# A change to a kernel

A Trainium2 kernel in raw Bass. Each change is traced through the code before it is run; then its result is given, and at the end why.

## The inputs

From the reference program:

~~~python
kernel_name = 'mk_macaron_d2_jaxref_r8_9ea596'
~~~

The reference program's inputs, by name, type and shape:

~~~text
L0_attn_x: float32 [32, 256, 128]
L0_attn_w_qkv: float32 [384, 128]
L0_attn_w_proj: float32 [128, 128]
L0_attn_b_proj: float32 [128]
L0_ffn_W_r: float32 [128, 128]
L0_ffn_W_k: float32 [128, 128]
L0_ffn_W_v: float32 [128, 128]
L0_ffn_mu_r: float32 [128]
L0_ffn_mu_k: float32 [128]
L1_attn_W_qkv: float32 [128, 3072]
L1_attn_b_qkv: float32 [3072]
L1_attn_W_out: float32 [1024, 128]
L1_attn_b_out: float32 [128]
L1_ffn_weight: float32 [128, 128]
L1_ffn_alpha: float32 [1]
L1_ffn_bias: float32 [128]
~~~

## The kernel

This version passes the check below. Parts that the changes do not touch are left out, as marked.

~~~python
from contextlib import ExitStack
import numpy as np
import concourse.bass as bass
from concourse import mybir
F32 = mybir.dt.float32
F32R = mybir.dt.float32r
ALU = mybir.AluOpType
ACT = mybir.ActivationFunctionType
AX_X = mybir.AxisListType.X
P = 128
NB, S, C = 32, 256, 128
J = S // P
H, D = 16, 64
PAIRS = H // 2
G = 2
HG = H // G
PG = PAIRS // G
VW = 96
ATTN0_SCALE = float(1.0 / np.sqrt(8.0).astype(np.float32))
EPS = 1e-5
LOAD = 4
class Step:
    def __init__(self, half, parity):
        self.half, self.parity = half, parity
    def back(self, lag):
        n = self.parity - lag
        return Step(self.half + (n - n % 2) // 2, n % 2)
    @property
    def n(self):
        return self.half * 2 + self.parity
    def within(self, count):
        return not isinstance(self.half, int) or 0 <= self.n < count
def run_steps(eng, count, lag, step):
    for t in range(lag):
        step(Step(t // 2, t % 2))
    with eng.Fori(lag // 2, count // 2) as half:
        step(Step(half, 0))
        step(Step(half, 1))
    for t in range(count, count + lag):
        step(Step(t // 2, t % 2))
def wait(eng, sem, value):
    if isinstance(value, int) and value <= 0:
        return
    eng.wait_ge(sem, value)
def macaron_kernel(nc, x_in, w_qkv0, w_proj0, b_proj0, W_r, W_k, W_v, mu_r, mu_k,
                   W_qkv1, b_qkv1, W_out1, b_out1, w_tern, alpha, bias_tern, pos_t, x_out):
    ctx = ExitStack()
    with ctx:
        def sb(name, shape, dt=F32):
            return ctx.enter_context(nc.sbuf_tensor(name, shape, dt))
        def sem(name):
            return ctx.enter_context(nc.semaphore(name))
# ... lines 53 to 61 left out
        WQ, WK, WV, WP, FR, FK, FV, TW = range(8)
# ... lines 63 to 73 left out
        banks = [ctx.enter_context(nc.psum_tensor(f"bank{i}", [P, 512], F32)) for i in range(8)]
        def halves(b, w=C):
            return banks[b][:, 0:J * w].rearrange("p (j c) -> p j c", j=J)
        block_entry = sem("consts_ready")
        loaded = [sem(f"x_loaded{i}") for i in range(NB // LOAD)]
        stored = sem("x_stored")
        w_loaded = sem("w_loaded")
        bias_loaded = sem("bias_loaded")
        ident_zeroed = sem("ident_zeroed")
        wT_ready = sem("wT_ready")
        w_ready = sem("w_ready")
        chain = sem("dve_chain")
        ln_var = sem("ln_var")
        ln_std = sem("ln_std")
        ln_ready = sem("ln_ready")
        tern_sum = sem("tern_sum")
        xin_v = x_in.rearrange("b (p j) c -> p b (j c)", j=J)
        xout_v = x_out.rearrange("b (p j) c -> p b (j c)", j=J)
# ... lines 92 to 94 left out
        def chained(dve, ins):
            chain_count[0] += 1
            ins.then_inc(chain, 1)
            dve.wait_ge(chain, chain_count[0])
        def setup_sync(sp):
            def load_x(b):
                sp.dma_start(x_flat[:, b:b + LOAD, :], xin_v[:, b:b + LOAD, :]).then_inc(loaded[b // LOAD], 16)
# ... lines 102 to 115 left out
        N_WDMA = 1 + 5 + 2 + 1
        N_BDMA = 3 * J
        def setup_pool(pool):
            pool.memset(ident[:, :], 0.0).then_inc(ident_zeroed, 1)
            pool.wait_ge(ident_zeroed, 1)
            pool.affine_select(out=ident[:, :], in_=ident[:, :], compare_op=ALU.not_equal, fill=1.0, base=0,
                               pattern=[[-1, P]], channel_multiplier=1).then_inc(block_entry, 1)
            pool.memset(xT[:, :, 0:1], 0.0).then_inc(block_entry, 1)
            pool.memset(ones[:, :], 1.0).then_inc(block_entry, 1)
        def setup_pe(pe):
            pe.wait_ge(w_loaded, 16 * N_WDMA)
            pe.wait_ge(block_entry, 3)
            for k in range(8):
                mm = pe.transpose(banks[k // 4][:, (k % 4) * P:(k % 4 + 1) * P], w_raw[:, k, :], ident[:, :])
            mm.then_inc(wT_ready, 1)
            pe.wait_ge(tern_sum, 1)
            pe.matmul(banks[2][:, 0:1], ones[:, :], tern[:, 0:1], start=True, stop=True).then_inc(tern_sum, 1)
        def setup_dve(dve):
            def stats_of(seqs):
                for b in seqs:
                    if b % LOAD == 0:
                        dve.wait_ge(loaded[b // LOAD], 16)
                    for j in range(J):
                        dve.bn_stats(stats[:, b * J + j, :], x[:, b, j, :]).then_inc(chain, 1)
                        chain_count[0] += 1
# ... lines 141 to 166 left out
        N_WREADY = 7
# ... lines 168 to 191 left out
        def layer_consts_act(act, k):
            act.wait_ge(ln_var, k + 1)
            act.activation(rstd[:, :], lnt[:, 0, :], ACT.Sqrt).then_inc(ln_std, 1)
        def normalise(eng, out, n):
            for j in range(J):
                at = n * J + j
                ins = eng.tensor_scalar(out[:, j, :], x_chunks[:, bass.ds(at, 1), :].rearrange("p o c -> p (o c)"),
                                        rstd[:, bass.ds(at, 1)], nbias[:, bass.ds(at, 1)], ALU.mult, ALU.add)
            return ins
        def add_stats(dve, n, sems):
            for j in range(J):
                at = n * J + j
                dve.bn_stats(stats[:, bass.ds(at, 1), :].rearrange("p o s -> p (o s)"),
                             x_chunks[:, bass.ds(at, 1), :].rearrange("p o c -> p (o c)")).then_inc(sems, 1)
        def seq(n):
            return x[:, bass.ds(n, 1), :, :].rearrange("p o j c -> p (o j) c")
        def ffn_layer(layer):
            names = "xn_ready t_ready xT_ready k_ready r_ready relu_ready gate_ready kact_ready kv_ready gated updated stats".split()
            q = {n: sem(f"f{layer}_{n}") for n in names}
            LAG = 6
            T_BANK, K_BANK, R_BANK, KV_BANK = (0, 1), (2, 3), (4, 5), (6, 7)
            PROJECT, VALUE, GATE, UPDATE = 1, 2, 3, 4
            def pool(eng):
                pass
            def pe(eng):
                if layer == 0:
                    eng.wait_ge(w_ready, N_WREADY)
                def step(t):
                    k = t.back(PROJECT)
                    if k.within(NB):
                        s = k.parity
                        eng.wait_ge(q["xT_ready"], k.n + 1)
                        wait(eng, q["relu_ready"], k.n - 1)
                        eng.matmul(banks[K_BANK[s]][:, 0:S], wk_now[:, :], xT[:, s, 1:1 + S], start=True, stop=False)
                        eng.matmul(banks[K_BANK[s]][:, 0:S], wk_prev[:, :], xT[:, s, 0:S], start=False,
                                   stop=True).then_inc(q["k_ready"], 1)
                    v = t.back(VALUE)
                    if v.within(NB):
                        s = v.parity
                        eng.wait_ge(q["kact_ready"], v.n + 1)
                        wait(eng, q["gated"], v.n - 1)
                        for j in range(J):
                            mm = eng.matmul(halves(KV_BANK[s])[:, j, :], kact[:, s, j::J], wT[:, FV, :],
                                            start=True, stop=True)
                        mm.then_inc(q["kv_ready"], 1)
                    if t.within(NB):
                        eng.wait_ge(q["xn_ready"], t.n + 1)
                        wait(eng, q["xT_ready"], t.n - 1)
                        for j in range(J):
                            mm = eng.transpose(halves(T_BANK[t.parity])[:, j, :], xn[:, t.parity, j, :], ident[:, :])
                        mm.then_inc(q["t_ready"], 1)
                    if k.within(NB):
                        s = k.parity
                        wait(eng, q["gate_ready"], k.n - 1)
                        for j in range(J):
                            eng.matmul(halves(R_BANK[s])[:, j, :], xT[:, s, 1 + j::J], wr_now[:, :],
                                       start=True, stop=False)
                            mm = eng.matmul(halves(R_BANK[s])[:, j, :], xT[:, s, j:S:J], wr_prev[:, :],
                                            start=False, stop=True)
                        mm.then_inc(q["r_ready"], 1)
                run_steps(eng, NB, LAG, step)
            def act(eng):
                layer_consts_act(eng, layer)
                def step(t):
                    if t.within(NB):
                        s = t.parity
                        eng.wait_ge(q["t_ready"], t.n + 1)
                        wait(eng, q["r_ready"], t.n - 1)
                        eng.copy(xT[:, s, 1:1 + S].rearrange("c (p j) -> c j p", j=J),
                                 halves(T_BANK[s])).then_inc(q["xT_ready"], 1)
                    k = t.back(PROJECT)
                    if k.within(NB):
                        s = k.parity
                        eng.wait_ge(q["k_ready"], k.n + 1)
                        wait(eng, q["kact_ready"], k.n - 1)
                        eng.activation(relu[:, s, :], banks[K_BANK[s]][:, 0:S], ACT.Relu).then_inc(q["relu_ready"], 1)
                        eng.wait_ge(q["r_ready"], k.n + 1)
                        wait(eng, q["gated"], k.n - 1)
                        eng.activation(gate[:, s, :, :], halves(R_BANK[s]), ACT.Sigmoid).then_inc(q["gate_ready"], 1)
                run_steps(eng, NB, LAG, step)
            def dve(eng):
                def step(t):
                    if t.within(NB):
                        wait(eng, q["t_ready"], t.n - 1)
                        normalise(eng, xn[:, t.parity], t.n).then_inc(q["xn_ready"], 1)
                    u = t.back(UPDATE)
                    if u.within(NB):
                        eng.wait_ge(q["gated"], u.n + 1)
                        eng.tensor_tensor(seq(u.n), seq(u.n), branch[:, u.parity, :, :],
                                          ALU.add).then_inc(q["updated"], 1)
                    g = t.back(GATE)
                    if g.within(NB):
                        s = g.parity
                        eng.wait_ge(q["kv_ready"], g.n + 1)
                        eng.wait_ge(q["gate_ready"], g.n + 1)
                        wait(eng, q["updated"], g.n - 1)
                        eng.tensor_tensor(branch[:, s, :, :], halves(KV_BANK[s]), gate[:, s, :, :],
                                          ALU.mult).then_inc(q["gated"], 1)
                    if u.within(NB):
                        eng.wait_ge(q["updated"], u.n + 1)
                        add_stats(eng, u.n, q["stats"])
                    k = t.back(PROJECT)
                    if k.within(NB):
                        s = k.parity
                        eng.wait_ge(q["relu_ready"], k.n + 1)
                        wait(eng, q["kv_ready"], k.n - 1)
                        eng.tensor_tensor(kact[:, s, :], relu[:, s, :], relu[:, s, :],
                                          ALU.mult).then_inc(q["kact_ready"], 1)
# ... lines 300 to 303 left out
        def tile(at, shape):
            n = int(np.prod(shape))
            v = work[:, at * 2 * S:at * 2 * S + n]
            names = "abcd"[:len(shape)]
            sizes = {k: d for k, d in zip(names[1:], shape[1:])}
            return v.rearrange(f"p ({' '.join(names)}) -> p {' '.join(names)}", **sizes)
# ... lines 310 to 320 left out
        def attn0_layer(layer):
            names = ("xn_ready t_ready xT_ready qk_ready qk_copied v_ready v_copied s_ready max_ready bias_ready "
                     "exp_ready den_ready pT_ready pT_copied o_ready o_copied y_ready updated stats xb_ready").split()
            q = {n: sem(f"a{layer}_{n}") for n in names}
            LAG = 8
            T_BANK, QK_BANK, V_BANK, PT_BANK, O_BANK, Y_BANK, S_BANK = 0, 1, 2, 3, 4, 5, (6, 7)
            TO_CHANNELS, QK, VALUES, SOFTMAX, TURN, WEIGH, OUTPUT = 1, 2, 3, 3, 4, 5, 6
            def pool(eng):
                eng.wait_ge(ln_ready, layer + 1)
                def step(t):
                    if t.within(NB):
                        eng.wait_ge(q["xn_ready"], t.n + 1)
                        eng.tensor_tensor(seq(t.n), seq(t.n), bproj_b[:, :, :], ALU.add).then_inc(q["xb_ready"], 1)
                run_steps(eng, NB, LAG, step)
            def pe(eng):
                def step(t):
# ... lines 337 to 346 left out
                    if o.within(NB):
                        s = o.parity
                        eng.wait_ge(q["pT_copied"], o.n + 1)
                        eng.wait_ge(q["v_copied"], o.n + 1)
                        wait(eng, q["o_copied"], o.n)
                        for j in range(J):
                            for c in range(J):
# ... lines 354 to 365 left out
                    if y.within(NB):
                        eng.wait_ge(q["o_copied"], y.n + 1)
                        wait(eng, q["updated"], y.n)
                        for j in range(J):
# ... lines 370 to 373 left out
                    if r.within(NB):
                        s = r.parity
                        eng.wait_ge(q["exp_ready"], J * (r.n + 1))
                        wait(eng, q["pT_copied"], r.n)
                        for c in range(J):
# ... lines 379 to 388 left out
                    if a.within(NB):
                        s = a.parity
                        eng.wait_ge(q["qk_copied"], a.n + 1)
                        wait(eng, q["exp_ready"], J * (a.n - 1))
                        for j in range(J):
                            mm = eng.matmul(halves(S_BANK[s], S)[:, j, :], qk[:, s, 0, j * P:(j + 1) * P],
# ... lines 395 to 397 left out
            def act(eng):
                layer_consts_act(eng, layer)
                def step(t):
                    a = t.back(QK)
                    if a.within(NB):
                        s = a.parity
                        eng.wait_ge(q["qk_ready"], a.n + 1)
                        wait(eng, q["s_ready"], a.n - 1)
                        eng.copy(qk[:, s, :, :], halves(QK_BANK, S)).then_inc(q["qk_copied"], 1)
                    x_ = t.back(TO_CHANNELS)
                    if x_.within(NB):
                        eng.wait_ge(q["t_ready"], x_.n + 1)
                        wait(eng, q["v_ready"], x_.n - 1)
                        eng.copy(xT[:, x_.parity, 1:1 + S].rearrange("c (p j) -> c j p", j=J),
                                 halves(T_BANK)).then_inc(q["xT_ready"], 1)
                    v = t.back(VALUES)
                    if v.within(NB):
                        eng.wait_ge(q["v_ready"], v.n + 1)
                        wait(eng, q["o_ready"], v.n - 1)
                        eng.copy(vrow[:, v.parity, :, :], halves(V_BANK)).then_inc(q["v_copied"], 1)
                    e = t.back(SOFTMAX)
                    if e.within(NB):
                        s = e.parity
                        eng.wait_ge(q["bias_ready"], e.n + 1)
                        wait(eng, q["pT_ready"], e.n - 1)
                        wait(eng, q["den_ready"], e.n - 1)
                        for j in range(J):
                            eng.activation(prob[:, s, j, :], halves(S_BANK[s], S)[:, j, :], ACT.Exp,
                                           bias=nmax_s[:, s, j:j + 1], scale=ATTN0_SCALE,
                                           accum_out=den[:, s, j:j + 1]).then_inc(q["exp_ready"], 1)
                run_steps(eng, NB, LAG, step)
            def dve(eng):
                def step(t):
                    o = t.back(WEIGH)
                    if o.within(NB):
                        s = o.parity
                        eng.wait_ge(q["den_ready"], o.n + 1)
                        eng.wait_ge(q["o_ready"], o.n + 1)
                        wait(eng, q["y_ready"], o.n - 1)
                        eng.tensor_tensor(orow[:, s, :, :], halves(O_BANK),
                                          rden[:, s, :].unsqueeze(2).to_broadcast([P, J, C]),
                                          ALU.mult).then_inc(q["o_copied"], 1)
                    if t.within(NB):
                        wait(eng, q["t_ready"], t.n - 1)
                        normalise(eng, xn[:, t.parity], t.n).then_inc(q["xn_ready"], 1)
                    r = t.back(TURN)
                    if r.within(NB):
                        eng.wait_ge(q["pT_ready"], r.n + 1)
                        wait(eng, q["o_ready"], r.n - 1)
                        eng.tensor_copy(probT[:, r.parity, :, :], halves(PT_BANK, S)).then_inc(q["pT_copied"], 1)
                    a = t.back(QK)
                    if a.within(NB):
                        eng.wait_ge(q["s_ready"], a.n + 1)
                        eng.tensor_reduce(nmax[:, a.parity, :], halves(S_BANK[a.parity], S), AX_X, ALU.max,
                                          negate=True).then_inc(q["max_ready"], 1)
                    e = t.back(SOFTMAX)
                    if e.within(NB):
                        eng.wait_ge(q["exp_ready"], J * (e.n + 1))
                        wait(eng, q["o_copied"], e.n - 1)
                        eng.reciprocal(rden[:, e.parity, :], den[:, e.parity, :]).then_inc(q["den_ready"], 1)
                    y = t.back(OUTPUT)
                    if y.within(NB):
                        eng.wait_ge(q["y_ready"], y.n + 1)
                        eng.wait_ge(q["xb_ready"], y.n + 1)
                        eng.tensor_tensor(seq(y.n), seq(y.n), halves(Y_BANK), ALU.add).then_inc(q["updated"], 1)
                        eng.wait_ge(q["updated"], y.n + 1)
                        add_stats(eng, y.n, q["stats"])
                    if a.within(NB):
                        eng.wait_ge(q["max_ready"], a.n + 1)
                        wait(eng, q["exp_ready"], J * (a.n - 1))
                        eng.tensor_scalar(nmax_s[:, a.parity, :], nmax[:, a.parity, :], ATTN0_SCALE, None,
                                          ALU.mult).then_inc(q["bias_ready"], 1)
                run_steps(eng, NB, LAG, step)
                eng.wait_ge(q["stats"], J * NB)
            return pool, pe, act, dve
        def tern_layer(layer, last):
            names = "xn_ready t_ready xT_ready y_ready updated stats xb_ready".split()
            q = {n: sem(f"t{layer}_{n}") for n in names}
            LAG = 6
            def pool(eng):
                eng.wait_ge(ln_ready, layer + 1)
                def step(t):
                    if t.within(NB):
                        eng.wait_ge(q["xn_ready"], t.n + 1)
                        eng.tensor_tensor(seq(t.n), seq(t.n), btern_b[:, :, :], ALU.add).then_inc(q["xb_ready"], 1)
                run_steps(eng, NB, LAG, step)
            def pe(eng):
                def step(t):
                    if t.within(NB):
                        eng.wait_ge(q["xn_ready"], t.n + 1)
                        wait(eng, q["xT_ready"], t.n - 1)
                        for j in range(J):
                            mm = eng.transpose(halves(t.parity)[:, j, :], xn[:, t.parity, j, :], ident[:, :])
                        mm.then_inc(q["t_ready"], 1)
                    k = t.back(1)
                    if k.within(NB):
                        s = k.parity
                        eng.wait_ge(q["xT_ready"], k.n + 1)
                        wait(eng, q["updated"], k.n - 1)
                        for j in range(J):
                            mm = eng.matmul(halves(2 + s)[:, j, :], xT[:, s, 1 + j * P:1 + (j + 1) * P], wT[:, TW, :],
                                            start=True, stop=True)
                        mm.then_inc(q["y_ready"], 1)
                run_steps(eng, NB, LAG, step)
            def act(eng):
                layer_consts_act(eng, layer)
                def step(t):
                    if t.within(NB):
                        eng.wait_ge(q["t_ready"], t.n + 1)
                        wait(eng, q["y_ready"], t.n - 1)
                        eng.copy(xT[:, t.parity, 1:1 + S], banks[t.parity][:, 0:S]).then_inc(q["xT_ready"], 1)
                run_steps(eng, NB, LAG, step)
            def dve(eng):
                def step(t):
                    if t.within(NB):
                        wait(eng, q["t_ready"], t.n - 1)
                        normalise(eng, xn[:, t.parity], t.n).then_inc(q["xn_ready"], 1)
                    d = t.back(3)
                    if not last and d.within(NB):
                        eng.wait_ge(q["updated"], d.n + 1)
                        add_stats(eng, d.n, q["stats"])
                    u = t.back(2)
                    if u.within(NB):
                        eng.wait_ge(q["y_ready"], u.n + 1)
                        eng.wait_ge(q["xb_ready"], u.n + 1)
                        eng.tensor_tensor(seq(u.n), seq(u.n), halves(2 + u.parity), ALU.add).then_inc(q["updated"], 1)
                run_steps(eng, NB, LAG, step)
                if not last:
                    eng.wait_ge(q["stats"], J * NB)
            def sync(eng):
                if last:
                    for b in range(0, NB, LOAD):
                        eng.wait_ge(q["updated"], b + LOAD)
                        eng.dma_start(xout_v[:, b:b + LOAD, :], x_flat[:, b:b + LOAD, :]).then_inc(stored, 16)
                    eng.wait_ge(stored, 16 * (NB // LOAD))
            return pool, pe, act, dve, sync
        wqk_hi = sb("wqk_hi", [P, 2, H * D], F32R)
        wqk_lo = sb("wqk_lo", [P, 2, H * D], F32R)
        wv_hi = sb("wv_hi", [P, H * D], F32R)
        wv_lo = sb("wv_lo", [P, H * D], F32R)
        wout = sb("wout", [P, PAIRS, C])
        bqk = sb("bqk", [P, 2, PAIRS])
        bv_b = sb("bv_b", [P, H * D])
        pos = sb("pos", [P, S])
        x_hi = sb("x_hi", [P, 2, S], F32R)
        x_lo = sb("x_lo", [P, 2, S], F32R)
        qk_parts = sb("qk_parts", [P, 2, 4, PAIRS, S], F32R)
        q_twice = qk_parts[:, :, 0, :, :]
        q_rest = qk_parts[:, :, 3, :, :]
        k_ones = qk_parts[:, :, 1, :, :]
        k_parts = qk_parts[:, :, 2, :, :]
        k_sum = sb("k_sum", [P, 2, S])
        v1 = sb("v1", [P, J, H, VW])
        nm1 = sb("nm1", [P, 2, 2 * J])
        m_rows = sb("m_rows", [2 * J, 2, P], F32R)
        p1 = sb("p1", [P, 2, 2, J, S])
        rden1 = sb("rden1", [P, 2, 2, J])
        o1 = tile(0, [J, H, D])
        o1T = tile(4, [PAIRS, S])
        w1_raw = v1[:, :, :, :].rearrange("p j h w -> p (j h w)")
        assert J * H * VW == 3 * H * D
        w1_loaded = sem("w1_loaded")
        w1_scaled = sem("w1_scaled")
        w1_hi = sem("w1_hi")
        w1_lo = sem("w1_lo")
        attn1_zeroed = sem("attn1_zeroed")
        bqk_scaled = sem("bqk_scaled")
        def attn1_setup_sync(sp):
            sp.dma_start(w1_raw[:, :], W_qkv1[:, :]).then_inc(w1_loaded, 16)
            sp.dma_start(wout[:, :, :], W_out1.rearrange("(i p) e -> p i e", p=P)).then_inc(w1_loaded, 16)
            sp.dma_start(pos[0:D, :], pos_t).then_inc(w1_loaded, 16)
            sp.dma_start(pos[D:P, :], pos_t).then_inc(w1_loaded, 16)
            for i in range(2):
                for pr in range(PAIRS):
                    at = i * H * D + pr * P
                    sp.dma_start(bqk[:, i, pr:pr + 1],
                                 b_qkv1[at:at + P].rearrange("(c o) -> c o", o=1)).then_inc(w1_loaded, 16)
            sp.dma_start(bv_b[:, :], b_qkv1[2 * H * D:3 * H * D].rearrange("(o c) -> o c", o=1)
                         .to_broadcast([P, H * D])).then_inc(w1_loaded, 16)
        N_W1DMA = 4 + 2 * PAIRS + 1
        def attn1_setup_act(act):
            act.wait_ge(w1_loaded, 16 * N_W1DMA)
            act.activation(bqk[:, 0, :], bqk[:, 0, :], ACT.Copy, scale=0.125).then_inc(bqk_scaled, 1)
            act.activation(w1_raw[:, 0:H * D], w1_raw[:, 0:H * D], ACT.Copy, scale=0.125).then_inc(w1_scaled, 1)
            act.wait_ge(w1_scaled, 1)
            act.copy(wqk_hi[:, :, :].rearrange("p z c -> p (z c)"), w1_raw[:, 0:2 * H * D]).then_inc(w1_hi, 1)
            act.copy(wv_hi[:, :], w1_raw[:, 2 * H * D:]).then_inc(w1_hi, 1)
        def attn1_setup_pool(pool):
            for tile in (q_rest, k_ones):
                for par in range(2):
                    pool.memset(tile[:, par].bitcast(F32), 0.0).then_inc(attn1_zeroed, 1)
            pool.wait_ge(attn1_zeroed, 4)
            pool.memset(k_ones[D:D + 1, 0, :, :].bitcast(F32), 1.0).then_inc(attn1_zeroed, 1)
            pool.wait_ge(attn1_zeroed, 5)
            pool.memset(k_ones[0:1, 1, :, :].bitcast(F32), 1.0).then_inc(attn1_zeroed, 1)
            pool.wait_ge(attn1_zeroed, 6)
            pool.wait_ge(w1_hi, 1)
            pool.tensor_tensor(wqk_lo[:, :, :].rearrange("p z c -> p (z c)"), w1_raw[:, 0:2 * H * D],
                               wqk_hi[:, :, :].rearrange("p z c -> p (z c)").bitcast(F32),
                               ALU.subtract).then_inc(w1_lo, 1)
            pool.wait_ge(w1_hi, 2)
            pool.tensor_tensor(wv_lo[:, :], w1_raw[:, 2 * H * D:], wv_hi[:, :].bitcast(F32),
                               ALU.subtract).then_inc(w1_lo, 1)
            pool.wait_ge(w1_lo, 2)
            pool.memset(v1[:, :, :, D:VW], 1.0).then_inc(attn1_zeroed, 1)
        def wait_attn1_ready(eng):
            eng.wait_ge(attn1_zeroed, 7)
            eng.wait_ge(w1_lo, 2)
            eng.wait_ge(bqk_scaled, 1)
        class Pair:
            def __init__(self, b, odd, pr):
                self.b, self.odd, self.pr = b, odd, pr
                self.n = b * PAIRS + pr
                self.slot = pr % 2
            def back(self, lag):
                seqs = (lag - self.pr + PAIRS - 1) // PAIRS if lag > self.pr else 0
                return Pair(self.b - seqs, (self.odd + seqs) % 2, (self.pr - lag) % PAIRS)
            @property
            def exists(self):
                return not isinstance(self.b, int) or 0 <= self.b < NB
        def run_pairs(eng, step):
            for b in (0, 1):
                for pr in range(PAIRS):
                    step(Pair(b, b, pr))
            with eng.Fori(1, NB // 2 - 1) as half:
                for odd in (0, 1):
                    for pr in range(PAIRS):
                        step(Pair(half * 2 + odd, odd, pr))
            for b in (NB - 2, NB - 1, NB):
                for pr in range(PAIRS):
                    step(Pair(b, b % 2, pr))
        MISC_USES = [(0, 1, "turn", 0, 1), (1, 0, "turn", 1, 1), (1, 1, "values", 0, 0), (2, 0, "values", 1, 0),
                     (3, 0, "turn", 2, 1), (4, 0, "tokens", 0, -1), (5, 0, "turn", 3, 1), (5, 1, "values", 2, 0),
                     (6, 0, "values", 3, 0), (6, 1, "output", 0, 1), (7, 0, "output", 1, 1), (7, 1, "output", 2, 1)]
        OUT_LAST = 2
        def misc_use(t, place):
            for pr, at, what, part, back in MISC_USES:
                if (pr, at) == (t.pr, place):
                    b = t.b - back
                    if not isinstance(b, int) or 0 <= b < NB:
                        return what, part, b
            return None
        def misc_before(t, place):
            k = [u[:2] for u in MISC_USES].index((t.pr, place))
            b = t.b
            while True:
                k -= 1
                if k < 0:
                    k, b = len(MISC_USES) - 1, b - 1
                if isinstance(b, int) and b < 0:
                    return "tokens", 0, 0
                _, _, what, part, back = MISC_USES[k]
                if not isinstance(b, int) or 0 <= b - back < NB:
                    return what, part, b - back
        def attn1_layer(layer):
            names = ("xn_ready t_ready x_hi_ready x_lo_ready k_ready q_ready q_hi_ready "
                     "q_lo_ready k_sum_ready k_hi_ready k_lo_ready v_ready v_copied max_scored max_ready mT_ready "
                     "mT_copied m_placed scores_ready exp_ready pv_ready rden_ready o_copied oT_ready oT_copied "
                     "y_ready updated stats xb_ready").split()
            q = {n: sem(f"b_{n}") for n in names}
            again_placed = [sem(f"b_again_placed{i}") for i in range(4)]
            Q_BANK, K_BANK, MAX_BANK, MISC, S_BANK, O_BANK = 0, 1, 2, 3, (4, 5), (6, 7)
            HALF = (slice(0, D), slice(D, P))
            VG = J * G
            TG = PAIRS // 2
            SPLIT_Q, MAXIMA, SCORES, WEIGH_ODD = 1, 3, 4, 5
            def o_pair(slot):
                return banks[O_BANK[slot]][:, 0:2 * J * VW].rearrange("p (h j w) -> p h j w", h=2, j=J)
            def pe(eng):
                def scores(u, par):
                    if par == 0:
                        eng.wait_ge(q["m_placed"], 32 * (u.n + 1))
                        eng.wait_ge(q["q_lo_ready"], 2 * (u.n + 1))
                    wait(eng, q["exp_ready"], 2 * u.n + par - 1)
                    for c in range(J):
                        keys = slice(c * P, (c + 1) * P)
                        out = halves(S_BANK[par], S)[:, c, :]
                        eng.matmul(out, k_parts[:, par, u.pr, keys], q_twice[:, par, u.pr, :], start=True, stop=False)
                        mm = eng.matmul(out, k_ones[:, par, u.pr, keys], q_rest[:, par, u.pr, :],
                                        start=False, stop=True)
                    mm.then_inc(q["scores_ready"], 1)
                def project(u, z):
                    if z == 1 and u.pr == 0:
                        eng.wait_ge(q["x_lo_ready"], u.b + 1)
                    wait(eng, q["k_sum_ready"] if z else q["q_lo_ready"], u.n if z else 2 * u.n)
                    cols = slice(u.pr * P, (u.pr + 1) * P)
                    out = banks[K_BANK if z else Q_BANK][:, 0:S]
                    eng.matmul(out, wqk_hi[:, z, cols], x_hi[:, u.odd, :], start=True, stop=False)
                    eng.matmul(out, wqk_hi[:, z, cols], x_lo[:, u.odd, :], start=False, stop=False)
                    eng.matmul(out, wqk_lo[:, z, cols], x_hi[:, u.odd, :], start=False,
                               stop=True).then_inc(q["k_ready"] if z else q["q_ready"], 1)
                def row_max(u, par):
                    if par == 0:
                        eng.wait_ge(again_placed[u.pr % 4], 32 * (2 * u.b + u.pr // 4 + 1))
                        eng.wait_ge(q["k_lo_ready"], 2 * (u.n + 1))
                        wait(eng, q["mT_copied"], u.n)
                    else:
                        eng.wait_ge(q["max_ready"], 2 * u.n + 1)
                    for j in range(J):
                        mm = eng.matmul(halves(MAX_BANK, S)[:, j, :], q_twice[:, par, u.pr, j * P:(j + 1) * P],
                                        k_parts[:, par, u.pr, :], start=True, stop=True)
                    mm.then_inc(q["max_scored"], 1)
                def turn_maxima(u):
                    eng.wait_ge(q["max_ready"], 2 * (u.n + 1))
                    eng.transpose(banks[MAX_BANK][0:2 * J, 0:P], nm1[:, u.slot, :],
                                  ident[:, :]).then_inc(q["mT_ready"], 1)
                def weigh(u, par):
                    eng.wait_ge(q["exp_ready"], 2 * u.n + par + 1)
                    if par == 0:
                        if u.pr % PG == 0:
                            eng.wait_ge(q["v_copied"], u.b * VG + J * (u.pr // PG + 1))
                        wait(eng, q["o_copied"], u.n - 1)
                    for j in range(J):
                        for c in range(J):
                            mm = eng.matmul(o_pair(u.slot)[:, par, j, :], p1[:, u.slot, par, c, j * P:(j + 1) * P],
                                            v1[:, c, 2 * u.pr + par, :], start=(c == 0), stop=(c == J - 1))
                    mm.then_inc(q["pv_ready"], 1)
                def misc(t, place):
                    use = misc_use(t, place)
                    if use is None:
                        return
                    what, part, b = use
                    last, last_part, last_b = misc_before(t, place)
                    if last == "values":
                        eng.wait_ge(q["v_copied"], last_b * VG + last_part + 1)
                    elif last == "turn":
                        eng.wait_ge(q["oT_copied"], last_b * TG + last_part + 1)
                    elif last == "tokens":
                        eng.wait_ge(q["x_lo_ready"], last_b + 1)
                    elif last_part == OUT_LAST:
                        eng.wait_ge(q["updated"], last_b + 1)
                    if what == "values":
                        g, j = part // J, part % J
                        cols = slice(g * HG * D, (g + 1) * HG * D)
                        toks = slice(j * P, (j + 1) * P)
                        out = banks[MISC][:, :]
                        hi, lo = x_hi[:, t.odd, toks], x_lo[:, t.odd, toks]
                        eng.matmul(out, hi, wv_hi[:, cols], start=True, stop=False)
                        eng.matmul(out, hi, wv_lo[:, cols], start=False, stop=False)
                        eng.matmul(out, lo, wv_hi[:, cols], start=False, stop=True).then_inc(q["v_ready"], 1)
                    elif what == "turn":
                        eng.wait_ge(q["o_copied"], b * PAIRS + 2 * (part + 1))
                        for i in range(2):
                            for j in range(J):
                                mm = eng.transpose(banks[MISC][:, (i * J + j) * P:(i * J + j + 1) * P],
                                                   o1[:, j, 4 * part + 2 * i:4 * part + 2 * i + 2, :]
                                                   .rearrange("p h d -> p (h d)"), ident[:, :])
                        mm.then_inc(q["oT_ready"], 1)
                    elif what == "output":
                        if part == 0:
                            eng.wait_ge(q["oT_copied"], TG * (b + 1))
                        j, pairs = ((0, (0, 1, 2, 3)), (0, (4, 5, 6, 7)), (1, range(PAIRS)))[part]
                        for i in pairs:
                            mm = eng.matmul(halves(MISC)[:, j, :], o1T[:, i, j * P:(j + 1) * P],
                                            wout[:, i, :], start=(i == 0), stop=(i == PAIRS - 1))
                        if part == OUT_LAST:
                            mm.then_inc(q["y_ready"], 1)
                    else:
                        turn_tokens(b)
                def turn_tokens(b):
                    eng.wait_ge(q["xn_ready"], b + 1)
                    for j in range(J):
                        mm = eng.transpose(halves(MISC)[:, j, :], xn[:, 0, j, :], ident[:, :])
                    mm.then_inc(q["t_ready"], 1)
                def step(t):
                    m, b, w = t.back(MAXIMA), t.back(SCORES), t.back(WEIGH_ODD)
                    if m.exists:
                        row_max(m, 0)
                    if t.exists:
                        project(t, 1)
                    if w.exists:
                        weigh(w, 1)
                    if m.exists:
                        row_max(m, 1)
                    misc(t, 0)
                    if b.exists:
                        scores(b, 0)
                        scores(b, 1)
                    if m.exists:
                        turn_maxima(m)
                    if t.exists:
                        project(t, 0)
                    misc(t, 1)
                    if b.exists:
                        weigh(b, 0)
                wait_attn1_ready(eng)
                turn_tokens(0)
                run_pairs(eng, step)
            def act(eng):
                layer_consts_act(eng, layer)
                wait_attn1_ready(eng)
                def exp(u, par):
                    eng.wait_ge(q["scores_ready"], 2 * u.n + par + 1)
                    wait(eng, q["pv_ready"], 2 * (u.n - 2) + par + 1)
                    eng.activation(p1[:, u.slot, par, :, :], halves(S_BANK[par], S), ACT.Exp).then_inc(q["exp_ready"], 1)
                def token_hi(b, odd):
                    eng.wait_ge(q["t_ready"], b + 1)
                    eng.copy(x_hi[:, odd, :], banks[MISC][:, 0:S]).then_inc(q["x_hi_ready"], 1)
                def misc(t, place):
                    use = misc_use(t, place)
                    if use is None:
                        return
                    what, part, b = use
                    if what == "turn":
                        eng.wait_ge(q["oT_ready"], b * TG + part + 1)
                        wait(eng, q["y_ready"], b)
                        eng.copy(o1T[:, 2 * part:2 * part + 2, :], halves(MISC, S)).then_inc(q["oT_copied"], 1)
                    elif what == "tokens":
                        token_hi(b, 1 - t.odd)
                def step(t):
                    b = t.back(SCORES)
                    misc(t, 0)
                    if b.exists:
                        exp(b, 0)
                        exp(b, 1)
                    misc(t, 1)
                    if t.exists:
                        eng.wait_ge(q["k_sum_ready"], t.n + 1)
                        for par in range(2):
                            r = HALF[par]
                            eng.copy(k_ones[r, par, t.pr, :], k_sum[r, t.slot, :]).then_inc(q["k_hi_ready"], 1)
                        eng.wait_ge(q["q_ready"], t.n + 1)
                        for par in range(2):
                            r = HALF[par]
                            eng.activation(q_twice[r, par, t.pr, :], banks[Q_BANK][r, 0:S], ACT.Identity,
                                           bias=bqk[r, 0, t.pr:t.pr + 1]).then_inc(q["q_hi_ready"], 1)
                token_hi(0, 0)
                run_pairs(eng, step)
            def dve(eng):
                wait_attn1_ready(eng)
                def norm(u):
                    eng.wait_ge(q["pv_ready"], 2 * (u.n + 1))
                    wait(eng, q["o_copied"], u.n - 1)
                    eng.reciprocal(rden1[:, u.slot, :, :], o_pair(u.slot)[:, :, :, D]).then_inc(q["rden_ready"], 1)
                    eng.wait_ge(q["rden_ready"], u.n + 1)
                    wait(eng, q["oT_ready"], (u.b - 1) * TG + u.pr // 2 + 1)
                    eng.tensor_tensor(o1[:, :, 2 * u.pr:2 * u.pr + 2, :].rearrange("p j h d -> p h j d"),
                                      o_pair(u.slot)[:, :, :, 0:D],
                                      rden1[:, u.slot, :, :].unsqueeze(3).to_broadcast([P, 2, J, D]),
                                      ALU.mult).then_inc(q["o_copied"], 1)
                def reduce(u, par):
                    eng.wait_ge(q["max_scored"], 2 * u.n + par + 1)
                    wait(eng, q["mT_ready"], u.n - 1)
                    eng.tensor_reduce(nm1[:, u.slot, par * J:(par + 1) * J], halves(MAX_BANK, S), AX_X, ALU.max,
                                      negate=True).then_inc(q["max_ready"], 1)
                def token_lo(b, odd):
                    eng.wait_ge(q["x_hi_ready"], b + 1)
                    eng.tensor_tensor(x_lo[:, odd, :], banks[MISC][:, 0:S], x_hi[:, odd, :].bitcast(F32),
                                      ALU.subtract).then_inc(q["x_lo_ready"], 1)
                def misc(t, place):
                    use = misc_use(t, place)
                    if use is None:
                        return
                    what, part, b = use
                    if what == "values":
                        g, j = part // J, part % J
                        cols = slice(g * HG * D, (g + 1) * HG * D)
                        eng.wait_ge(q["v_ready"], b * VG + part + 1)
                        wait(eng, q["pv_ready"], (b - 1) * H + (g + 1) * HG)
                        eng.tensor_tensor(v1[:, j, g * HG:(g + 1) * HG, 0:D],
                                          banks[MISC][:, :].rearrange("p (h d) -> p h d", d=D),
                                          bv_b[:, cols].rearrange("p (h d) -> p h d", d=D),
                                          ALU.add).then_inc(q["v_copied"], 1)
                    elif what == "output" and part == OUT_LAST:
                        eng.wait_ge(q["y_ready"], b + 1)
                        eng.wait_ge(q["xb_ready"], b + 1)
                        eng.tensor_tensor(seq(b), seq(b), halves(MISC), ALU.add).then_inc(q["updated"], 1)
                        eng.wait_ge(q["updated"], b + 1)
                        add_stats(eng, b, q["stats"])
                    elif what == "tokens":
                        token_lo(b, 1 - t.odd)
                def step(t):
                    h, m, w = t.back(SPLIT_Q), t.back(MAXIMA), t.back(WEIGH_ODD)
                    if t.pr == 3 and (not isinstance(t.b, int) or t.b < NB - 1):
                        eng.wait_ge(q["t_ready"], t.b + 1)
                        normalise(eng, xn[:, 0], t.b + 1).then_inc(q["xn_ready"], 1)
                    if m.exists:
                        reduce(m, 0)
                    if h.exists:
                        for par in range(2):
                            r = HALF[par]
                            eng.wait_ge(q["q_hi_ready"], 2 * h.n + par + 1)
                            eng.scalar_tensor_tensor(out=q_rest[r, par, h.pr, :], in0=banks[Q_BANK][r, 0:S],
                                                     scalar=bqk[r, 0, h.pr:h.pr + 1],
                                                     in1=q_twice[r, par, h.pr, :].bitcast(F32),
                                                     op0=ALU.add, op1=ALU.subtract).then_inc(q["q_lo_ready"], 1)
                    if m.exists:
                        reduce(m, 1)
                    misc(t, 0)
                    if m.exists:
                        eng.wait_ge(q["mT_ready"], m.n + 1)
                        wait(eng, q["m_placed"], 32 * (m.n - 1))
                        eng.tensor_copy(m_rows[:, m.slot, :], banks[MAX_BANK][0:2 * J, 0:P]).then_inc(q["mT_copied"], 1)
                    if t.exists:
                        eng.wait_ge(q["k_ready"], t.n + 1)
                        wait(eng, q["k_lo_ready"], 2 * (t.n - 1))
                        wait(eng, q["k_hi_ready"], 2 * (t.n - 1))
                        eng.scalar_tensor_tensor(out=k_sum[:, t.slot, :], in0=banks[K_BANK][:, 0:S],
                                                 scalar=bqk[:, 1, t.pr:t.pr + 1], in1=pos[:, :], op0=ALU.add,
                                                 op1=ALU.add).then_inc(q["k_sum_ready"], 1)
                    if w.exists:
                        norm(w)
                    misc(t, 1)
                normalise(eng, xn[:, 0], 0).then_inc(q["xn_ready"], 1)
                token_lo(0, 0)
                run_pairs(eng, step)
                eng.wait_ge(q["stats"], J * NB)
            def pool(eng):
                eng.wait_ge(ln_ready, layer + 1)
                def step(t):
                    if not t.exists:
                        return
                    for par in range(2):
                        r = HALF[par]
                        eng.wait_ge(q["k_hi_ready"], 2 * t.n + par + 1)
                        wait(eng, q["k_lo_ready"], 2 * t.n + par)
                        eng.tensor_tensor(k_parts[r, par, t.pr, :], k_sum[r, t.slot, :],
                                          k_ones[r, par, t.pr, :].bitcast(F32), ALU.subtract).then_inc(q["k_lo_ready"], 1)
                    if t.pr == 2:
                        eng.wait_ge(q["k_lo_ready"], 2 * (t.n + 1))
                        eng.wait_ge(q["xn_ready"], t.b + 1)
                        eng.tensor_tensor(seq(t.b), seq(t.b), bout_b[:, :, :], ALU.add).then_inc(q["xb_ready"], 1)
                run_pairs(eng, step)
            def sync(eng):
                def step(t):
                    h, m = t.back(SPLIT_Q), t.back(MAXIMA)
                    if h.exists:
                        for par in range(2):
                            r, o = HALF[par], HALF[1 - par]
                            eng.wait_ge(q["q_hi_ready"], 2 * h.n + par + 1)
                            eng.wait_ge(q["k_hi_ready"], 2 * h.n + par + 1)
                            eng.dma_start(qk_parts[o, par, 0:3:2, h.pr, :].bitcast(F32),
                                          qk_parts[r, par, 0:2, h.pr, :].bitcast(F32)
                                          ).then_inc(again_placed[h.pr % 4], 16)
                    if m.exists:
                        eng.wait_ge(q["mT_copied"], m.n + 1)
                        for par, row in ((0, D), (1, 0)):
                            eng.dma_start(q_rest[row:row + 1, par, m.pr, :].bitcast(F32)
                                          .rearrange("o (j p) -> o j p", j=J),
                                          m_rows[par * J:(par + 1) * J, m.slot, :].bitcast(F32)
                                          ).then_inc(q["m_placed"], 16)
                run_pairs(eng, step)
            return pool, pe, act, dve, sync
        ffn_a = ffn_layer(0)
        attn_b = attn0_layer(1)
        ffn_c = ffn_layer(2)
        tern_d = tern_layer(3, last=False)
        attn_e = attn1_layer(4)
        tern_f = tern_layer(5, last=True)
        layers = (ffn_a, attn_b, ffn_c, tern_d, attn_e, tern_f)
        block = ctx.enter_context(nc.Block())
        @block.sync
        def _(sp):
            setup_sync(sp)
            attn1_setup_sync(sp)
            attn_e[4](sp)
            tern_f[4](sp)
        @block.gpsimd
        def _(pool):
            setup_pool(pool)
            for layer in layers:
                if layer is ffn_c:
                    attn1_setup_pool(pool)
                layer[0](pool)
        @block.tensor
        def _(pe):
            setup_pe(pe)
            for layer in layers:
                layer[1](pe)
        @block.scalar
        def _(act):
            for layer in layers:
                if layer is attn_b:
                    attn1_setup_act(act)
                layer[2](act)
        @block.vector
        def _(dve):
            setup_dve(dve)
            for layer in layers:
                layer_consts_dve(dve)
                layer[3](dve)
_INS = ['L0_attn_x', 'L0_attn_w_qkv', 'L0_attn_w_proj', 'L0_attn_b_proj', 'L0_ffn_W_r', 'L0_ffn_W_k', 'L0_ffn_W_v',
        'L0_ffn_mu_r', 'L0_ffn_mu_k', 'L1_attn_W_qkv', 'L1_attn_b_qkv', 'L1_attn_W_out', 'L1_attn_b_out',
        'L1_ffn_weight', 'L1_ffn_alpha', 'L1_ffn_bias']
def position_table():
    positions = np.arange(S, dtype=np.float32)[:, None]
    div = np.exp(np.arange(0, D, 2, dtype=np.float32) * np.float32(-(np.log(10000.0) / D)))
    table = np.zeros((S, D), np.float32)
    table[:, 0::2] = np.sin(positions * div)
    table[:, 1::2] = np.cos(positions * div)
    return np.ascontiguousarray(table.reshape(P, J, D).transpose(2, 1, 0).reshape(D, S))
def kernel(**inputs):
    import concourse.bacc as _bacc
    from concourse.bass_utils import run_bass_kernel_spmd as _run
    nc = _bacc.Bacc("TRN2", target_bir_lowering=False, num_devices=1)
    arrays, args = {}, []
    for name in _INS:
        a = np.ascontiguousarray(inputs[name])
        arrays[f"in_{name}"] = a
        args.append(nc.dram_tensor(f"in_{name}", a.shape, mybir.dt.from_np(a.dtype), kind="ExternalInput").ap())
    arrays["position_table"] = position_table()
    args.append(nc.dram_tensor("position_table", (D, S), F32, kind="ExternalInput").ap())
    args.append(nc.dram_tensor("out", (NB, S, C), F32, kind="ExternalOutput").ap())
    macaron_kernel(nc, *args)
    r = _run(nc, [arrays], core_ids=[0])
    return r.results[0]["out"]
~~~

## The check

Each version is built for the chip and then run in the instruction-level simulator with its race detector on. The run must end, and the outputs must be finite and agree with the reference within bounds. A version can fail by a data race, a semaphore race, a deadlock, NaN or inf, wrong values, a read of memory that it has not written, or a refusal by the build. The simulator fills memory that was never written with NaN and refuses most reads of bytes that still belong to an earlier tile.

## Change 1, to the kernel above

~~~diff
--- before.py
+++ after.py
@@ -626,9 +626,10 @@
             for b in (NB - 2, NB - 1, NB):
                 for pr in range(PAIRS):
                     step(Pair(b, b % 2, pr))
-        MISC_USES = [(0, 1, "turn", 0, 1), (1, 0, "turn", 1, 1), (1, 1, "values", 0, 0), (2, 0, "values", 1, 0),
-                     (3, 0, "turn", 2, 1), (4, 0, "tokens", 0, -1), (5, 0, "turn", 3, 1), (5, 1, "values", 2, 0),
-                     (6, 0, "values", 3, 0), (6, 1, "output", 0, 1), (7, 0, "output", 1, 1), (7, 1, "output", 2, 1)]
+            step(Pair(NB + 1, 1, 0))
+        MISC_USES = [(0, 0, "output", 2, 2), (0, 1, "turn", 0, 1), (1, 1, "values", 0, 0), (2, 0, "turn", 1, 1),
+                     (3, 0, "values", 1, 0), (4, 0, "turn", 2, 1), (4, 1, "tokens", 0, -1), (5, 0, "values", 2, 0),
+                     (6, 0, "turn", 3, 1), (6, 1, "values", 3, 0), (7, 0, "output", 0, 1), (7, 1, "output", 1, 1)]
         OUT_LAST = 2
         def misc_use(t, place):
             for pr, at, what, part, back in MISC_USES:
@@ -660,7 +661,7 @@
             HALF = (slice(0, D), slice(D, P))
             VG = J * G
             TG = PAIRS // 2
-            SPLIT_Q, MAXIMA, SCORES, WEIGH_ODD = 1, 3, 4, 5
+            SPLIT_Q, MAXIMA, SCORES, WEIGH_ODD = 1, 3, 5, 6
             def o_pair(slot):
                 return banks[O_BANK[slot]][:, 0:2 * J * VW].rearrange("p (h j w) -> p h j w", h=2, j=J)
             def pe(eng):
~~~

### Trace

1. The diff, in order.
   - `run_pairs` gains `step(Pair(NB + 1, 1, 0))`, which runs on PE, ACT, DVE, Pool and SP.
   - `MISC_USES` is reordered. Output part 2 moves to (0,0) with back 2, tokens to (4,1), and turns and values shift. This touches bank 3 (`MISC`), `o1T`, `x_hi`, `x_lo`, `v1`, `y_ready` and `updated`.
   - `SCORES` goes from 4 to 5 and `WEIGH_ODD` from 5 to 6. This touches the timing of `scores`, `weigh`, `exp` and `norm`, hence `m_placed`, `q_rest`, `p1`, banks 4-7 and `o1`.

2. Does the extra step index anything out of range? `Pair(33,1,0)` does not exist. `back(3)`, `back(5)` and `back(6)` each give b=32, which does not exist either. Place 0 gives output 2 with b=31; place 1 gives turn b=32, which returns None. `misc_before` at (33,0) gives output 1 of b=31, so there is no wait. The last output is therefore emitted once, and `y_ready` reaches 32.

3. Is bank 3 handed over correctly?
   - Output parts 0, 1 and 2 sit at (7,0), (7,1) and the next (0,0), with no other use between them.
   - At b=2, turn 0 at (0,1) waits `updated` >= 1 for output 2 of b=0. DVE supplies that in `misc(t, 0)` of the same step, before its end.
   - At b=1, (0,0) does not exist, and `misc_before` of (0,1) falls back to values 3 of b=0.
   - At b=0, values 0 falls back to tokens 0.
   
   Each handover has its wait.

4. Do turns, values and tokens meet their producers?
   - Turn 0 of b at (b+1,0) needs pair 1, normalised at 1+6=7, which is (b,7). Turn 3 at (b+1,6) needs pair 7 at 13, which is (b+1,5).
   - Values 0 at (b,1) needs `pv_ready` (b-1)*16+8; the odd weigh of pair 3 is in step 9, which is (b,1), earlier on PE. Values 2 at (b,5) needs pair 7 at 13, the same step, and `weigh(w, 1)` precedes `misc(t, 0)`.
   - Tokens at (4,1) follow `normalise` at pr 3. ACT's place 1 precedes its k copies, and PE's tokens depend on no ACT result from later in that step.
   - The ACT write of `o1T` waits `y_ready` >= b, met by output 2 just before turn 0.
   
   No cycle appears here.

5. Do the eight-deep `qk_parts` slots survive the longer lag? Slot pr is rewritten for n+8 at step n+8, behind `k_ready` or `q_ready` of that step. `scores` reads it at n+5, earlier on PE, and the Trainium skill says matmuls complete in program order. `p1`, banks 4-5 and banks 6-7 keep their count waits on `exp_ready`, `pv_ready` and `o_copied`. These hold.

6. What does `m_placed` count at `eng.wait_ge(q["m_placed"], 32 * (u.n + 1))`? SP issues two DMAs per pair, 16 each, after `eng.wait_ge(q["mT_copied"], m.n + 1)`, without waiting for earlier DMAs. `mT_copied` n needs `mT_ready`, from `turn_maxima(m)` in step n+3.
   - Before, with lag 4, `scores(0)` ran in step 4 ahead of `turn_maxima` of pair 1 on PE. Pair 1's DMAs could not start until the wait for 32 had passed, so only pair 0 could supply the 32.
   - After, with lag 5, step 4 runs `turn_maxima` of pair 1 with no `scores` before it. DVE copies `m_rows` slot 1 with `wait(eng, q["m_placed"], 32 * (m.n - 1))`, which is 0 and skipped. SP then issues pair 1's DMAs. In step 5 PE waits for 32 while up to 64 can arrive from four DMAs.

7. Does anything order pair 0's DMAs before pair 1's? Both are issued from SP onto one semaphore. The Trainium skill's DMA page says completion is not FIFO per issuing engine, and that with two DMAs in flight on one semaphore a wait can pass on the later one's increments. Pair 1's DMAs can thus fill part of the 32 while a `q_rest` row of pair 0 is still unwritten.

8. Middle and end. For n=100, the wait for 3232 stands with pair 101 already issuable, and DVE's wait for pair 101 asks only 3200. For n=254, pair 255 is issuable likewise. DVE's wait for m=n+2 asks 32*(n+1), equally ambiguous, though `scores(n)` in step n+5 precedes its `turn_maxima`. `again_placed` keeps four semaphores and an unchanged lag of 3, so it stays exact.

9. Weighing: the misc reordering, the extra step and the slots close. The `m_placed` wait loses the PE order that made it exact, from pair 0 onward and by construction rather than timing. The consequence is a possible early read of `q_rest`, but the ambiguous wait comes first, so the forecast is a semaphore race.

Verdict before the run: it fails with a semaphore race (chance of passing: 6 in 100).

### Result

The version failed with a semaphore race.

~~~text
SemaphoreRace: PE (I-2161) waits for semaphore $194 b_m_placed >= 32, which can be met by SP (I-115) (incremented it to 16), SP (I-116) (incremented it to 32) and also by SP (I-124) (incremented it to 48), SP (I-125) (incremented it to 64): on hardware the wait may pass after either.
~~~

## Trying a fix

Step 6 already finds this: `b_m_placed` >= 32 is PE's wait in `scores` for pair 0. I-115 and I-116 (to 16 and 32) match pair 0's SP DMAs, I-124 and I-125 (to 48 and 64) pair 1's, admitted by `SCORES` = 5. At most two pairs overlap, so a semaphore per slot, also for DVE's wait, restores exact counts.

~~~diff
--- before.py
+++ after.py
@@ -654,8 +654,9 @@
             names = ("xn_ready t_ready x_hi_ready x_lo_ready k_ready q_ready q_hi_ready "
                      "q_lo_ready k_sum_ready k_hi_ready k_lo_ready v_ready v_copied max_scored max_ready mT_ready "
-                     "mT_copied m_placed scores_ready exp_ready pv_ready rden_ready o_copied oT_ready oT_copied "
+                     "mT_copied scores_ready exp_ready pv_ready rden_ready o_copied oT_ready oT_copied "
                      "y_ready updated stats xb_ready").split()
             q = {n: sem(f"b_{n}") for n in names}
             again_placed = [sem(f"b_again_placed{i}") for i in range(4)]
+            m_placed = [sem(f"b_m_placed{i}") for i in range(2)]
             Q_BANK, K_BANK, MAX_BANK, MISC, S_BANK, O_BANK = 0, 1, 2, 3, (4, 5), (6, 7)
             HALF = (slice(0, D), slice(D, P))
@@ -668,5 +669,5 @@
                 def scores(u, par):
                     if par == 0:
-                        eng.wait_ge(q["m_placed"], 32 * (u.n + 1))
+                        eng.wait_ge(m_placed[u.slot], 32 * (u.b * (PAIRS // 2) + u.pr // 2 + 1))
                         eng.wait_ge(q["q_lo_ready"], 2 * (u.n + 1))
                     wait(eng, q["exp_ready"], 2 * u.n + par - 1)
@@ -888,5 +889,5 @@
                     if m.exists:
                         eng.wait_ge(q["mT_ready"], m.n + 1)
-                        wait(eng, q["m_placed"], 32 * (m.n - 1))
+                        wait(eng, m_placed[m.slot], 32 * (m.b * (PAIRS // 2) + m.pr // 2))
                         eng.tensor_copy(m_rows[:, m.slot, :], banks[MAX_BANK][0:2 * J, 0:P]).then_inc(q["mT_copied"], 1)
                     if t.exists:
@@ -937,5 +938,5 @@
                                           .rearrange("o (j p) -> o j p", j=J),
                                           m_rows[par * J:(par + 1) * J, m.slot, :].bitcast(F32)
-                                          ).then_inc(q["m_placed"], 16)
+                                          ).then_inc(m_placed[m.slot], 16)
                 run_pairs(eng, step)
             return pool, pe, act, dve, sync
~~~

On one slot's semaphore, pair n+2 can add only after `turn_maxima(n+2)`, which follows `scores(n)` and its wait on PE in step n+5. DVE's wait precedes the copy that releases pair m, so it counts exactly the earlier pairs of that slot. PAIRS is even, so each sequence adds four pairs per slot. One more semaphore is used. The remaining risk is a fault in the reordered bank 3 uses that the first message hid. Chance of passing: 88 in 100.

The patched version passed the check.

The run confirms that a semaphore per slot clears the message and that the new counts pass in simulation; the patched version was not run on a chip. The patch cures the fault at the price of one semaphore more. It keeps the longer lags, the new order of bank 3's uses and the overlap of two pairs' DMAs. The changed wait in DVE was not tested apart from the one in PE.

## Why change 1 failed

A wait for a count is exact when every increment that it does not count comes after the wait or after the counted ones. Program order on PE gave that at `SCORES` = 4: `scores` of a pair stood ahead of the next pair's `turn_maxima`. The message names a wait for which neither order holds, and the Trainium skill's DMA page says that two DMAs in flight on one semaphore can let such a wait pass early. A chip could therefore read a `q_rest` row not yet placed (not run).

The trace in hindsight. The forecast was right. Steps 6 and 7 decided it and hold: the first finds the lost order on PE, the second the completion rule.

Step 8's doubt about DVE's wait, `32*(n+1)` for m=n+2, is not named by the message; the repair also moves that wait to the per-slot semaphore. Steps 2 to 5 on the extra step, bank 3 and the slots are supported by the patched version, which keeps the reordering and the lags of 5 and 6; that says nothing about a chip.

To carry over. When a pipeline lag grows by a step, recheck every wait on a semaphore shared by DMAs of successive items: find what kept the next item's DMAs from issuing before the wait passed, and whether the new lag still leaves it ahead. The wait also stays exact if the next item's DMAs are ordered after the increments that the wait counts.
